# A change to a kernel

A Trainium2 kernel in raw Bass. Each change is traced through the code before it is run; then its result is given, and at the end why.

## The inputs

From the reference program:

~~~python
kernel_name = 'mk_flamingo_gated_d1_seqx_r8_35eb1a'
~~~

The reference program's inputs, by name, type and shape:

~~~text
x: float32 [32, 128, 128]
ctx_1024: float32 [32, 128, 128]
g_xattn: float32 [1]
g_ffn: float32 [1]
L0_ffn_in_proj_w: float32 [384, 128]
L0_ffn_in_proj_b: float32 [384]
L0_ffn_out_proj_w: float32 [128, 128]
L0_ffn_out_proj_b: float32 [128]
L0_ffn_gate_w: float32 [8, 128]
L0_ffn_gate_b: float32 [8]
L0_ffn_expert_w: float32 [8, 128, 128]
L0_ffn_expert_b: float32 [8, 128]
L0_ffn_ln1_w: float32 [128]
L0_ffn_ln1_b: float32 [128]
L0_ffn_ln2_w: float32 [128]
L0_ffn_ln2_b: float32 [128]
~~~

## The kernel

This version passes the check below. Parts that the changes do not touch are left out, as marked.

~~~python
from contextlib import ExitStack
import numpy as np
import concourse.bass as bass
from concourse import mybir
ALU = mybir.AluOpType
ACT = mybir.ActivationFunctionType
AX_X = mybir.AxisListType.X
F32 = mybir.dt.float32
BF16 = mybir.dt.bfloat16
P = 128
B = 32
H = 16
D = P // H
HS = H // 2
NE = 8
HALF = NE // 2
G = 2
W = G * P
GROUPS = B // G
TILES = G * 4
HEADS = 4
# ... lines 22 to 26 left out
STACK = SLOTS + 1
LAG = 13
AV_LAG = LAG + 2
# ... lines 30 to 38 stand in the diff
DRAIN = LAST_TILE + 1
DRAINS = 8
WHOLE = PAIRED // 4 - 2
# ... lines 42 to 44 left out
SCALE = float(D) ** -0.5
EPS = 1e-5
MASKED = -1e30
def gated_block_kernel(nc, x, ctx_in, g_x, g_f, wq_t, wk_t, wv_t, wo_t, bq, bk, bv, bo,
# ... lines 49 to 51 left out
    with es:
        def sb(name, shape, dt=F32):
            return es.enter_context(nc.sbuf_tensor(name, shape, dt))
        def sem(name):
            return es.enter_context(nc.semaphore(name))
        idf = sb("idf", [P, P])
# ... lines 58 to 71 left out
        x_all = sb("x_all", [P, B, P]); c_all = sb("c_all", [P, B, P])
        xn2_all = sb("xn2_all", [P, B, P]); att_all = c_all
        qk = [sb(f"qk{i}", [P, HS, 2, W], BF16) for i in range(RING)]
        krow = sb("krow", [P, W], BF16)
        qrow = [sb(f"qrow{i}", [P, W], BF16) for i in range(2)]
        vaug = [sb(f"vaug{i}", [P, G, H, 48]) for i in range(RING)]
# ... lines 78 to 81 left out
        txr = sb("txr", [P, 2 * W])
        r32 = sb("r32", [P, 2 * W])
        part = [sb(f"part{i}", [P, 2 * PARTS, W], BF16) for i in range(2)]
        nm = [sb(f"nm{i}", [P, H]) for i in range(2)]
        mr = [sb(f"mr{i}", [P, H]) for i in range(2)]
        mst = [[sb(f"mst{y}{i}", [P, P], BF16) for i in range(2)] for y in range(2)]
# ... lines 88 to 94 stand in the diff
        st_bank = [ps(f"st_bank{i}", [P, 512]) for i in range(2)]
        u_bank = [ps(f"u_bank{i}", [P, 512]) for i in range(2)]
        t_bank = ps("t_bank", [P, 512])
        m_bank = ps("m_bank", [P, 512])
        m_bank_b = m_bank[:, :].bitcast(BF16)
        c_idf = sem("identity_loaded"); c_idb = sem("small_identity_loaded"); c_gates = sem("gates_loaded")
        c_tanh = sem("tanh_ready"); c_half = sem("exponent_set"); c_two = sem("expert_bias_zeroed")
        c_mst = sem("max_stacks_set"); c_low = [sem(f"lower_set{i}") for i in range(RING)]; c_val = [sem(f"value_columns_set{i}") for i in range(RING)]
        c_late = sem("later_constants_loaded"); c_l2 = sem("last_norm_gated"); c_w = sem("weights_permuted")
        c_zero = sem("rows_zeroed"); c_mz = sem("max_stacks_zeroed"); c_rows = sem("constant_rows_set"); c_krow = sem("constant_rows_stacked")
        x_in = [sem(f"x_loaded{i}") for i in range(AHEAD)]
        stat = sem("stats"); rstd_s = sem("rstd_steps"); ln = sem("ln_applied"); ln2 = sem("ln_second_applied"); perm = sem("context_permuted")
        rope = sem("rope_steps"); vx = sem("x_values"); vy = sem("y_values")
        tr = sem("transposed"); txr_s = sem("y_inputs_t_copied"); proj = sem("y_qk_projected")
        vproj = sem("y_v_projected"); h0_s = sem("high_parts"); r_s = sem("rests_of_high")
        h1_s = sem("middle_parts"); h2_s = sem("low_parts")
        stk = [sem(f"stacks_written{i}") for i in range(RING)]; sc = sem("scores"); mx = sem("maxima")
# ... lines 112 to 118 stand in the diff
        def in_y(u):
            return GROUPS <= u < UNITS
        def is_seq(q):
            return 0 <= q < SEQS
# ... lines 123 to 128 stand in the diff
        def one(t, q):
            return t[:, q % B, :]
        def stacked(u):
            return 16 * STACK * (u // RING + 1)
        def high_parts(u):
            return u + 1 if u < GROUPS else 2 * (u + 1) - GROUPS
        def rows_done(u):
            return (u + 1) * G if u < GROUPS else GROUPS * G + u - GROUPS + 1
        def row(sp, dst, src, semaphore):
            n = src.shape[0]
            sp.dma_start(dst, src.rearrange("(o n) -> o n", o=1).broadcast_to([dst.shape[0], n])
                         ).then_inc(semaphore, 16)
        def value_columns(engine, i):
            engine.memset(vaug[i][:, :, :, :], 0.0).then_inc(c_low[i], 1)
            engine.wait_ge(c_low[i], 1)
            engine.memset(vaug[i][:, :, :, 16 + D:17 + D], 1.0).then_inc(c_val[i], 1)
        def load_one(queue, u, dst, src):
            queue.dma_start(pair(dst, u), pair(src.rearrange("b s d -> s b d"), u)).then_inc(x_in[u % AHEAD], 16)
# ... lines 147 to 151 left out
        def later_constants(sp, first, end):
# ... lines 153 to 157 left out
            for i in range(first, end):
# ... lines 159 to 167 left out
                elif i == LATER - 1:
                    sp.dma_start(ebs[NE:G * NE, P:W], exp_b).then_inc(c_late, 16)
# ... lines 170 to 183 left out
            return qk[(q // G) % RING][SLOTS:P:8, :, 0, (q % G) * P:(q % G + 1) * P]
        def transposed_bank(m):
# ... lines 186 to 194 stand in the diff
                if 0 <= u < UNITS:
                    if u >= RING:
                        sp.wait_ge(st, (u - RING + 1) * TILES)
                    sp.dma_start(qk[u % RING][SLOTS:P:8, :, 0, :], qrow[in_y(u)][:, :]).then_inc(stk[u % RING], 16)
                    sp.wait_ge(h0_s, high_parts(u))
# ... lines 200 to 205 left out
                if AHEAD <= s + 7 < GROUPS:
# ... lines 207 to 212 left out
            sp.wait_ge(mts_s, SEQS)
            sp.wait_ge(mrow[q % 2], 16 * (q // 2))
            sp.dma_start(max_row(q), mts[q % 2][:, :]).then_inc(mrow[q % 2], 16)
        def pool_attention(pool, early):
            def deviation(u):
                pool.wait_ge(stat, (u + 1) * 4)
                if u >= 2:
                    pool.wait_ge(ln, rows_done(u - 2))
                by = 1.0 / SCALE ** 2 if in_x(u) else 1.0
                pool.tensor_scalar(ve[u % 2][:, :], mv[u % 2][:, :, 1], by, EPS * by,
                                   ALU.mult, ALU.add).then_inc(rstd_s, 1)
                pool.wait_ge(rstd_s, u * 2 + 1)
                pool.tensor_tensor(rstd[u % 2][:, :], ve[u % 2][:, :], mhalf[:, :], ALU.pow).then_inc(rstd_s, 1)
            def second_row(u):
                pool.wait_ge(rstd_s, u * 2 + 2)
                pool.tensor_scalar(one(xn2_all, u * G + 1), one(x_all, u * G + 1), mv[u % 2][:, 1, 0:1],
                                   rstd[u % 2][:, 1:2], ALU.subtract, ALU.mult).then_inc(ln2, 1)
# ... lines 230 to 235 left out
            def rotate(u, step):
# ... lines 237 to 255 left out
            def add_attention_bias(u):
                pool.wait_ge(tr, u + 1)
                pool.tensor_tensor(pair(xn2_all, u), pair(xn2_all, u), bob[:, :].unsqueeze(1).broadcast_to([P, G, P]),
                                   ALU.add).then_inc(biased, 1)
            def middle_part(u):
                pool.wait_ge(r_s, high_parts(u))
                pool.tensor_scalar(part[u % 2][:, 1:2 * PARTS:PARTS, :], r32[:, :].rearrange("c (o t) -> c o t", o=2), 1.0, 0.0,
                                   ALU.mult, ALU.add).then_inc(h1_s, 1)
            def low_part(u):
                pool.wait_ge(h1_s, u + 1)
                pool.tensor_tensor(part[u % 2][:, 2:2 * PARTS:PARTS, :], r32[:, :].rearrange("c (o t) -> c o t", o=2),
                                   part[u % 2][:, 1:2 * PARTS:PARTS, :], ALU.subtract).then_inc(h2_s, 1)
            def max_split(q):
                b = q % 2
                to = mst[q >= B][b][:, :].rearrange("q (half p hs) -> q half p hs", half=2, hs=HS)
# ... lines 271 to 275 left out
                pool.tensor_scalar(to[:, :, 0, :], whole, 1.0, 0.0, ALU.mult, ALU.add).then_inc(ms, 1)
                pool.wait_ge(ms, 4 * q + 1)
                pool.tensor_tensor(rest, whole, to[:, :, 0, :], ALU.subtract).then_inc(ms, 1)
                pool.wait_ge(ms, 4 * q + 2)
# ... lines 280 to 288 stand in the diff
                    pool.wait_ge(c_late, 16 * LATER)
# ... lines 290 to 316 stand in the diff
                    if t == 6:
                        permute_context(s + 3)
# ... lines 319 to 321 stand in the diff
        def pe_attention(pe, early):
            def transpose_inputs(u):
                if in_x(u):
                    pe.wait_ge(ln, (u + 1) * G)
                    pe.wait_ge(perm, u + 1)
                    srcs = [xp[u % 2][:, 0, :], xp[u % 2][:, 1, :], cp[u % 2][:, 0, :], cp[u % 2][:, 1, :]]
# ... lines 328 to 337 stand in the diff
            def project(u):
                pe.wait_ge(txr_s, u - GROUPS + 1)
# ... lines 340 to 348 stand in the diff
                rows = slice(64 * half, 64 * half + 64)
                outs = slice(64 * block, 64 * block + 64)
                to = bank[outs, :].rearrange("p (j k) -> p j k", j=HEADS)[:, :, outs]
                pe.matmul(to, idb[rows, rows], mask[rows, rows].unsqueeze(1).broadcast_to([64, HEADS, 64]),
                          start=True, stop=False, skip_group_check=True)
            def product(bank, n, j, keys_first, quarters):
                u, t = divmod(n, TILES)
# ... lines 356 to 361 left out
                masked = in_y(u)
                for outs in (slice(0, 64), slice(64, P)) if quarters else (slice(0, P),):
                    ins = pe.matmul(to[outs, :], fixed[:, outs], moving,
                                    start=not masked, stop=True, skip_group_check=masked)
                return ins
            def scores(n, m):
# ... lines 368 to 387 left out
                for j in range(HEADS):
                    if n is not None:
                        ins = product(s_bank[n % 2], n, j, False, quarters)
                        if j == HEADS - 1:
                            ins.then_inc(sc, 1)
                    if m is not None:
                        ins = product(st_bank[m % 2], m, j, True, quarters)
                        if j == HEADS - 1:
                            ins.then_inc(st, 1)
            def scores_of_two(m):
# ... lines 398 to 406 left out
                for j in range(HEADS):
                    for half in range(2):
                        ins = product(transposed_bank(m + half), m + half, j, True, True)
                        if j == HEADS - 1:
                            ins.then_inc(st, 1)
            def av(m):
                u, t = divmod(m, TILES)
                b, r, half = t // 4, (t % 4) // 2, t % 2
                pe.wait_ge(ex, m + 1)
                if t == 0:
                    if in_y(u):
                        pe.wait_ge(vy, u - GROUPS + 1)
# ... lines 419 to 425 stand in the diff
                    ins = pe.matmul(u_bank[b][32 * j:32 * j + 32, r * P:(r + 1) * P], v, pt[m % 4][:, j, :],
                                    start=half == 0, stop=half == 1, skip_group_check=True)
                ins.then_inc(av_s, 1)
            def transpose_max(q):
# ... lines 430 to 438 stand in the diff
                    ins = pe.transpose(u_bank[q % 2][:, W + r * P:W + (r + 1) * P], us[q % 2][:, r * P:(r + 1) * P],
                                       idf[:, :])
                ins.then_inc(ut, 1)
            for n in range(FIRST_SLOT, DRAIN):
                s, t = divmod(n, TILES)
                if n == 0:
                    pe.wait_ge(c_krow, 16 * RING)
                    pe.wait_ge(c_idb, 16)
# ... lines 447 to 482 stand in the diff
                if m - 2 < LAST_TILE:
                    av(m - 2)
                    av(m - 1)
        def act_attention(act, early):
            def high_part(u):
                if in_x(u):
                    act.wait_ge(tr, u + 1)
                else:
                    act.wait_ge(proj, u - GROUPS + 1)
                if u >= 2:
                    act.wait_ge(stk[(u - 2) % RING], stacked(u - 2))
                if in_x(u):
                    act.activation(part[u % 2][:, 0:2 * PARTS:PARTS, :],
                                   t_bank[:, :].rearrange("c (o t) -> c o t", o=2), ACT.Copy).then_inc(h0_s, 1)
# ... lines 497 to 500 left out
            def copy_inputs_t(u):
                act.wait_ge(tr, u + 1)
                if u > GROUPS:
                    act.wait_ge(vproj, u - GROUPS)
                act.activation(txr[:, :], t_bank[:, :], ACT.Copy).then_inc(txr_s, 1)
            def values(u):
                act.wait_ge(x_in[u % AHEAD], 32 * (u // AHEAD + 1))
                if u >= RING:
                    act.wait_ge(av_s, (u - RING + 1) * TILES)
                else:
                    act.wait_ge(c_val[u], 1)
                act.activation(vaug[u % RING][:, :, :, 16:16 + D],
                               pair(c_all, u).rearrange("k b (h d) -> k b h d", d=D), ACT.Copy).then_inc(vx, 1)
# ... lines 514 to 519 left out
            def copy_max(q):
# ... lines 521 to 523 left out
                act.activation(mts[q % 2][:, :], m_bank_b[:, 0:P], ACT.Copy).then_inc(mts_s, 1)
                act.wait_ge(mts_s, q + 1)
                act.dma_start(max_row(q), mts[q % 2][:, :]).then_inc(mrow[q % 2], 16)
            def copy_u(q):
                act.wait_ge(av_s, 4 * q + 4)
                if q >= 2:
                    act.wait_ge(ut, q - 1)
                act.activation(us[q % 2][:, :], u_bank[q % 2][:, 0:W], ACT.Copy).then_inc(ucopy, 1)
            for n in range(FIRST_SLOT, DRAIN):
                s, t = divmod(n, TILES)
                if s == LATE_STEP and t == TILES - 1:
                    act.wait_ge(c_late, 16 * LATER)
                    for dst, src, by in ((wqp, wq, SCALE), (wkp, wk, 1.0)):
                        act.activation(dst[:, :].rearrange("i (half d hs) -> i half d hs", half=2, hs=HS),
                                       src[:, :].rearrange("i (d hs half) -> i half d hs", half=2, hs=HS),
# ... lines 539 to 564 stand in the diff
                if m < LAST_TILE:
                    exp(m)
                    exp(m + 1)
                early(n)
        def dve_attention(dve, early):
            def statistics(u):
                if in_x(u):
                    dve.wait_ge(x_in[u % AHEAD], 32 * (u // AHEAD + 1))
                else:
                    dve.wait_ge(res, (u - GROUPS + 1) * G)
                if u >= 2:
                    dve.wait_ge(ln, rows_done(u - 2))
                if in_y(u - 2):
                    dve.wait_ge(ln2, u - 2 - GROUPS + 1)
                for b in range(G):
                    dve.bn_stats(stats[u % 2][:, b, :], one(x_all, u * G + b)).then_inc(stat, 1)
# ... lines 581 to 583 left out
            def normalised(u):
                dve.wait_ge(rstd_s, u * 2 + 2)
                if u >= 2:
                    dve.wait_ge(tr, u - 1)
                for b in range(G):
                    dve.tensor_scalar(xp[u % 2][:, b, :].rearrange("q (x hs) -> q x hs", hs=HS),
                                      one(x_all, u * G + b).rearrange("q (hs x) -> q x hs", hs=HS),
                                      mv[u % 2][:, b, 0:1], rstd[u % 2][:, b:b + 1],
                                      ALU.subtract, ALU.mult).then_inc(ln, 1)
            def first_row(u):
                dve.wait_ge(rstd_s, u * 2 + 2)
                dve.tensor_scalar(one(xn2_all, u * G), one(x_all, u * G), mv[u % 2][:, 0, 0:1],
                                  rstd[u % 2][:, 0:1], ALU.subtract, ALU.mult).then_inc(ln, 1)
            def rest_of_high(u):
                dve.wait_ge(h0_s, high_parts(u))
                if u >= 1:
                    dve.wait_ge(h2_s, u)
                if in_x(u):
                    dve.tensor_tensor(r32[:, :].rearrange("c (o t) -> c o t", o=2),
                                      t_bank[:, :].rearrange("c (o t) -> c o t", o=2),
                                      part[u % 2][:, 0:2 * PARTS:PARTS, :], ALU.subtract).then_inc(r_s, 1)
                else:
                    for o, bias in enumerate((bqsc, bks)):
                        dve.scalar_tensor_tensor(out=r32[:, o * W:(o + 1) * W], in0=t_bank[:, o * W:(o + 1) * W],
                                                 scalar=bias[:, 0:1], in1=part[u % 2][:, PARTS * o, :],
# ... lines 609 to 617 stand in the diff
                q, t = divmod(n, 4)
                r, half = t // 2, t % 2
                dve.wait_ge(sc, n + 1)
                if t == 0 and q >= 2:
                    dve.wait_ge(ms, 4 * (q - 2) + 4)
                first = HS * half + HEADS * r
# ... lines 624 to 645 stand in the diff
                dve.tensor_copy(mts[q % 2][:, :], m_bank_b[:, 0:P]).then_inc(mts_s, 1)
            def copy_u(q):
                dve.wait_ge(av_s, 4 * q + 4)
                dve.wait_ge(ut, q - 1)
                dve.tensor_copy(us[q % 2][:, :], u_bank[q % 2][:, 0:W]).then_inc(ucopy, 1)
            for n in range(FIRST_SLOT, DRAIN):
                s, t = divmod(n, TILES)
                if n == TILES:
                    dve.wait_ge(c_tanh, 1)
                if s == LATE_STEP + 2 and t == 0:
                    dve.wait_ge(c_late, 16 * LATER)
# ... lines 657 to 670 stand in the diff
                    value_columns(dve, 0)
                if n == FIRST_SLOT + TILES + 2:
# ... lines 673 to 687 stand in the diff
                if n == 4 * WHOLE + U_NORM:
                    normalise(WHOLE)
                if d == 0:
                    copy_max(SEQS - 1)
                early(n)
                if d % 2 == 0:
                    copy_u(WHOLE + 1 + d // 2)
                else:
                    normalise(WHOLE + 1 + d // 2)
        def rstd_of(pool, v_in, v_eps, r_out, semaphore, k):
            pool.tensor_scalar(v_eps, v_in, 1.0, EPS, ALU.mult, ALU.add).then_inc(semaphore, 1)
# ... lines 699 to 724 left out
        H1 = 1 + 2 * G
# ... lines 726 to 734 left out
        def logit_columns(g):
            first = 0 if g else W
# ... lines 737 to 751 left out
        def z_pe(pe):
            def transpose_att(g, gc):
                i = gc % 2
                pe.wait_ge(norm, B + (g + 1) * G)
# ... lines 756 to 761 stand in the diff
                    ins = pe.transpose(t_bank[:, b * P:(b + 1) * P], one(att_all, g * G + b), idf[:, :])
                ins.then_inc(z_ot, 1)
            def project(g, gc):
# ... lines 765 to 771 stand in the diff
                    dst = m_bank[:, b * P:(b + 1) * P]
                    ins = pe.matmul(dst, zo_t[i][:, b * P:(b + 1) * P], wo[:, :], start=True, stop=True)
                ins.then_inc(z_proj, 1)
            def transpose_n(g, gc):
# ... lines 776 to 781 stand in the diff
                for b in range(G):
                    ins = pe.transpose(t_bank[:, b * P:(b + 1) * P], zn[i][:, b, :], idf[:, :])
                ins.then_inc(z_nt, 1)
            def logits(g, gc):
                i = gc % 2
                pe.wait_ge(z_x1c, g + 1)
                if gc == 1:
                    pe.wait_ge(norm, SEQS - 1)
                if gc >= 1:
                    pe.wait_ge(z_gate, (g - 1) * GATE + 1)
                    pe.wait_ge(z_gtc, g)
                for b in range(G):
                    ins = pe.matmul(logit_columns(g)[:, b * NE:(b + 1) * NE], zx1t[i][:, b * P:(b + 1) * P], gwt[:, :],
                                    start=True, stop=True)
                ins.then_inc(z_lg, 1)
            def experts(g, gc, k):
# ... lines 798 to 805 left out
                for b in range(G):
                    ins = pe.matmul(e_bank[b][k][:, :], zx1t[i][:, b * P:(b + 1) * P],
# ... lines 808 to 815 left out
            def gated_sum(g, gc):
# ... lines 817 to 825 left out
                for e in range(HALF // 2):
                    ins = pe.matmul(dst.rearrange("q (b d) -> q b d", b=G), idf[:, :], zyp[:, :, e, :],
# ... lines 828 to 838 left out
            def body(s, c):
# ... lines 840 to 851 left out
                if in_z(c, 0):
                    project(s, c)
                if in_z(c, 1):
# ... lines 855 to 872 stand in the diff
                if n == DRAIN + 7:
                    experts(0, 0, 1)
                    transpose_att(2, 2)
                    gates_t(0, 0)
            def steps():
                project(2, 2)
                logits(1, 1)
# ... lines 880 to 882 left out
        def z_act(act):
            def copy_att(g, gc):
# ... lines 885 to 888 left out
                act.activation(zo_t[i][:, :], t_bank[:, 0:W], ACT.Copy).then_inc(z_otc, 1)
            def copy_x1(g, gc):
                i = gc % 2
                act.wait_ge(z_nt, g + 1)
                if gc >= 2:
                    act.wait_ge(z_y[1], g - 1)
                act.activation(zx1t[i][:, :], t_bank[:, 0:W], ACT.Identity, bias=l1bc[:, :],
                               scale=l1wc[:, :]).then_inc(z_x1c, 1)
# ... lines 897 to 903 left out
            def gates_exp(g, gc):
                act.wait_ge(z_gate, g * GATE + 2)
                for b in range(G):
                    ins = act.activation(zp[:, b, :], zl[:, b, :], ACT.Exp, bias=zm[:, b:b + 1])
                ins.then_inc(z_exp, 1)
# ... lines 909 to 914 left out
            def gate_experts(g, gc):
# ... lines 916 to 920 left out
                for b in range(G):
                    for e in range(HALF):
                        ins = act.activation(zyg[:, b, e, :], e_bank[b][1][:, e * P:(e + 1) * P], ACT.Copy,
                                             scale=zg[i][:, b, HALF + e:HALF + e + 1])
                ins.then_inc(z_yg, 1)
            def gate_last_experts(g, gc):
# ... lines 927 to 930 left out
                for e in range(HALF):
                    for b in range(G):
                        ins = act.activation(zyg[:, b, e, :], e_bank[b][1][:, e * P:(e + 1) * P], ACT.Copy,
                                             scale=zg[i][:, b, HALF + e:HALF + e + 1])
                    ins.then_inc(z_yg, 1)
            def body(s, c):
                if in_z(c, 2):
                    gates_exp(s - 2, c - 2)
# ... lines 939 to 946 left out
                if in_z(c, 1):
                    copy_x1(s - 1, c - 1)
# ... lines 949 to 963 stand in the diff
                    copy_gates(0, 0)
                    gate_experts(0, 0)
# ... lines 966 to 975 left out
        def z_dve(dve):
            def attention_sum(g, gc):
                i = gc % 2
                dve.wait_ge(z_proj, g + 1)
                dve.wait_ge(biased, g + 1)
                dve.tensor_tensor(zh[i][:, :, :], m_bank[:, 0:W].rearrange("q (b d) -> q b d", b=G),
                                  zpair(xn2_all, g), ALU.add).then_inc(z_h, 1)
                dve.wait_ge(z_h, g * H1 + 1)
                for b in range(G):
                    dve.bn_stats(zst[i][:, b, :], zh[i][:, b, :]).then_inc(z_h, 1)
                dve.wait_ge(z_h, g * H1 + 1 + G)
                for b in range(G):
                    dve.bn_aggr(zmv[i][:, b, :], zst[i][:, b, :]).then_inc(z_h, 1)
            def normalise1(g, gc):
                i = gc % 2
                dve.wait_ge(z_rs, (g + 1) * 2)
                if gc >= 2:
                    dve.wait_ge(z_nt, g - 1)
                    dve.wait_ge(z_x1, (g - 2) * 2 + 1)
                for b in range(G):
                    dve.tensor_scalar(zn[i][:, b, :], zh[i][:, b, :], zmv[i][:, b, 0:1], zrs[i][:, b:b + 1],
                                      ALU.subtract, ALU.mult).then_inc(z_n, 1)
# ... lines 998 to 1076 left out
            def body(s, c):
# ... lines 1078 to 1083 left out
                if in_z(c, 1):
                    normalise1(s - 1, c - 1)
                if in_z(c, 2):
                    experts(s - 2, c - 2)
                if in_z(c, 0):
                    attention_sum(s, c)
                if in_z(c, 3):
                    all_experts(s - 3, c - 3)
                    if s - 3 == LAST - 1:
                        weigh(LAST - 1)
                    if s - 3 == LAST:
                        close(LAST - 1)
# ... lines 1096 to 1111 stand in the diff
            def steps():
                attention_sum(2, 2)
                z_steps(body)
            return early, steps
        def z_pool(pool):
            def x1(g, gc):
                i = gc % 2
                pool.wait_ge(z_n, (g + 1) * G)
                pool.tensor_tensor(zw[:, :, :], zn[i][:, :, :], l1w[:, :].unsqueeze(1).broadcast_to([P, G, P]),
                                   ALU.mult).then_inc(z_x1, 1)
                pool.wait_ge(z_x1, g * 2 + 1)
                if gc >= 2:
                    pool.wait_ge(z_acc, (g - 2) * ACC + G)
                pool.tensor_tensor(zx1[i][:, :, :], zw[:, :, :], l1b[:, :].unsqueeze(1).broadcast_to([P, G, P]),
                                   ALU.add).then_inc(z_x1, 1)
# ... lines 1127 to 1138 left out
            def factor1(g, gc):
                i = gc % 2
                pool.wait_ge(z_h, (g + 1) * H1)
                if gc >= 2:
                    pool.wait_ge(z_n, (g - 1) * G)
                rstd_of(pool, zmv[i][:, :, 1], zve[i][:, :], zrs[i][:, :], z_rs, g * 2)
# ... lines 1145 to 1154 left out
            def body(s, c):
# ... lines 1156 to 1163 left out
                if in_z(c, 0):
                    factor1(s, c)
                if in_z(c, 3) and s - 3 < LAST:
                    factor2(s - 3, c - 3)
            def early(n):
                if n == DRAIN - 18:
                    for t in (l2w, l2b):
                        pool.tensor_scalar(t[:, :], t[:, :], tg[:, 1:2], 0.0, ALU.mult, ALU.add).then_inc(c_l2, 1)
                    pool.wait_ge(c_l2, 2)
                g = n - DRAIN + 17
# ... lines 1174 to 1186 stand in the diff
                z_steps(body)
            return early, steps
# ... lines 1189 to 1192 left out
        def _(sp):
            load_one(sp, 0, x_all, x)
            sp.dma_start(idf[:, :], ident).then_inc(c_idf, 16)
            load_one(sp, 1, x_all, x)
# ... lines 1197 to 1286 left out
~~~

## The check

Each version is built for the chip and then run in the instruction-level simulator with its race detector on. The run must end, and the outputs must be finite and agree with the reference within bounds. A version can fail by a data race, a semaphore race, a deadlock, NaN or inf, wrong values, a read of memory that it has not written, or a refusal by the build. The simulator fills memory that was never written with NaN and refuses most reads of bytes that still belong to an earlier tile.

## Change 1, to the kernel above

~~~diff
--- before.py
+++ after.py
@@ -30,9 +30,12 @@
 U_COPY = AV_LAG + 4
 U_TURN = U_COPY + 1
 U_NORM = U_COPY + 2
-U_ADD = U_COPY + 3
+PAIR_TURN = TILES + AV_LAG + 2
+PAIR_NORM = PAIR_TURN + 1
+PAIR_ADD = PAIR_TURN + 2
 UNITS = 2 * GROUPS
 SEQS = UNITS * G
+APART = SEQS - 6
 LAST_TILE = UNITS * TILES
 FIRST_SLOT = -3 * TILES
 PAIRED = LAST_TILE + 1 - LAG
@@ -88,7 +91,7 @@
         mts = [sb(f"mts{i}", [P, P], BF16) for i in range(2)]
         pt = [sb(f"pt{i}", [P, HEADS, P]) for i in range(4)]
         us = [sb(f"us{i}", [P, W]) for i in range(2)]
-        rec = [sb(f"rec{i}", [P, H]) for i in range(2)]; ao = [sb(f"ao{i}", [P, P]) for i in range(2)]
+        rec = [sb(f"rec{i}", [P, H]) for i in range(2)]; ao = [sb(f"ao{i}", [P, G, P]) for i in range(2)]; recs = sb("recs", [P, G * H])
         def ps(name, shape, dt=F32):
             return es.enter_context(nc.psum_tensor(name, shape, dt))
         s_bank = [ps(f"s_bank{i}", [P, 512]) for i in range(2)]
@@ -112,7 +115,7 @@
         ms = sem("max_split_steps"); mt = sem("max_transposed"); mts_s = sem("max_t_copied")
         mrow = [sem(f"max_rows_written{b}") for b in range(2)]
         st = sem("scores_t"); ex = sem("exponentials"); av_s = sem("av")
-        ucopy = sem("u_copied"); ut = sem("u_transposed"); rec_s = sem("reciprocal"); norm = sem("normalised")
+        ucopy = sem("u_copied"); ut = sem("u_transposed"); rec_s = sem("reciprocal"); recs_s = sem("pair_reciprocals"); norm = sem("normalised")
         res = sem("x_residual_added"); biased = sem("attention_bias_added")
         def in_x(u):
             return 0 <= u < GROUPS
@@ -123,6 +126,9 @@
         def seq_at(n, delay):
             q, r = divmod(n - delay, 4)
             return q if r == 0 and is_seq(q) else None
+        def turned_unit(n, delay):
+            v, r = divmod(n - delay, TILES)
+            return v if r == 0 and 0 <= v < APART // G else None
         def pair(t, u):
             g = u % GROUPS
             return t[:, g * G:(g + 1) * G, :]
@@ -186,9 +192,9 @@
             if m < PAIRED:
                 return st_bank[m % 2]
             return (s_bank, st_bank)[(m - PAIRED) // 2 % 2][m % 2]
-        def seq_between(n, delay):
+        def seq_between(n, delay, first):
             q = seq_at(n, delay)
-            return q if q is not None and q <= WHOLE else None
+            return q if q is not None and first <= q <= WHOLE else None
         def sp_attention(sp):
             for s in range(FIRST_SLOT // TILES, UNITS):
                 u = s + 2
@@ -280,9 +286,9 @@
                 pool.tensor_scalar(to[:, :, 1, :], rest, 1.0, 0.0, ALU.mult, ALU.add).then_inc(ms, 1)
                 pool.wait_ge(ms, 4 * q + 3)
                 pool.tensor_tensor(to[:, :, 2, :], rest, to[:, :, 1, :], ALU.subtract).then_inc(ms, 1)
-            def add_residual(q):
-                pool.wait_ge(norm, q + 1)
-                pool.tensor_tensor(one(x_all, q), one(x_all, q), ao[q % 2][:, :], ALU.add).then_inc(res, 1)
+            def add_residual(v):
+                pool.wait_ge(norm, (v + 1) * G)
+                pool.tensor_tensor(pair(x_all, v), pair(x_all, v), ao[v % 2][:, :, :], ALU.add).then_inc(res, G)
             for n in range(FIRST_SLOT, DRAIN):
                 s, t = divmod(n, TILES)
                 if s == LATE_STEP + 1 and t == 0:
@@ -290,27 +296,14 @@
                 q = seq_at(n, 4)
                 if q is not None:
                     max_split(q)
-                q = seq_at(n, U_ADD)
-                if q is not None and q < B:
-                    add_residual(q)
-                if in_y(s + 3):
+                v = turned_unit(n, PAIR_ADD)
+                if v is not None and in_x(v):
+                    add_residual(v)
+                if 0 <= s + 1 < UNITS:
+                    if t == 0:
+                        middle_part(s + 1)
                     if t == 1:
-                        second_row(s + 3)
-                        rotate(s + 3, 0)
-                    if t == 2:
-                        rotate(s + 3, 1)
-                        rotate(s + 3, 2)
-                if 0 <= s + 2 < UNITS:
-                    if t == (4 if in_x(s + 2) else 5):
-                        middle_part(s + 2)
-                    if t == (5 if in_x(s + 2) else 6):
-                        low_part(s + 2)
-                if in_y(s + 2) and t == 3:
-                    add_attention_bias(s + 2)
-                if in_y(s + 3) and t == 5:
-                    rotate(s + 3, 3)
-                if in_y(s + 4) and t == 7:
-                    deviation(s + 4)
+                        low_part(s + 1)
                 if in_x(s + 3):
                     if t == 5:
                         deviation(s + 3)
@@ -319,6 +312,20 @@
                 early(n)
             for n in range(DRAIN, DRAIN + DRAINS):
                 early(n)
+                if in_y(s + 4) and t == 5:
+                    deviation(s + 4)
+                if in_y(s + 3):
+                    if t == 2:
+                        second_row(s + 3)
+                    if t == 3:
+                        rotate(s + 3, 0)
+                    if t == 5:
+                        rotate(s + 3, 1)
+                        rotate(s + 3, 2)
+                    if t == 6:
+                        rotate(s + 3, 3)
+                if in_y(s + 2) and t == 7:
+                    add_attention_bias(s + 2)
         def pe_attention(pe, early):
             def transpose_inputs(u):
                 if in_x(u):
@@ -328,10 +335,10 @@
                 else:
                     pe.wait_ge(rope, (u - GROUPS + 1) * 4)
                     srcs = [xr[:, 0, :], xr[:, 1, :], one(xn2_all, u * G), one(xn2_all, u * G + 1)]
-                if u > GROUPS:
-                    pe.wait_ge(vy, u - GROUPS)
-                elif u >= 1:
+                if u >= 1:
                     pe.wait_ge(r_s, high_parts(u - 1))
+                if u >= 5:
+                    pe.wait_ge(norm, (u - 4) * G)
                 for i, a in enumerate(srcs):
                     ins = pe.transpose(t_bank[:, i * P:(i + 1) * P], a, idf[:, :])
                 ins.then_inc(tr, 1)
@@ -340,9 +347,9 @@
                 pe.matmul(t_bank[:, 0:W], wqp[:, :], txr[:, 0:W], start=True, stop=True)
                 pe.matmul(t_bank[:, W:2 * W], wkp[:, :], txr[:, 0:W], start=True, stop=True).then_inc(proj, 1)
             def project_v(u):
-                pe.wait_ge(r_s, high_parts(u))
-                for b in range(G):
-                    ins = pe.matmul(t_bank[:, b * P:(b + 1) * P], txr[:, (G + b) * P:(G + b + 1) * P], wv[:, :],
+                pe.wait_ge(mts_s, (u - 2) * G)
+                for b in range(G):
+                    ins = pe.matmul(m_bank[:, W + b * P:W + (b + 1) * P], txr[:, (G + b) * P:(G + b + 1) * P], wv[:, :],
                                     start=True, stop=True)
                 ins.then_inc(vproj, 1)
             def triangle(bank, mask, block, half):
@@ -419,7 +426,11 @@
                     else:
                         pe.wait_ge(vx, u + 1)
                 if t % 4 == 0 and m >= TILES:
-                    pe.wait_ge(norm, m // 4 - 1)
+                    q = m // 4 - G
+                    if q < APART:
+                        pe.wait_ge(ucopy, q + 1)
+                    else:
+                        pe.wait_ge(norm, q + 1)
                 for j in range(HEADS):
                     h = 2 * (HEADS * r + j) + half
                     v = vaug[u % RING][:, b, h, 16 * (1 - half):16 * (1 - half) + 32]
@@ -430,9 +441,20 @@
                 pe.wait_ge(ms, 4 * q + 4)
                 if q >= 1:
                     pe.wait_ge(mts_s, q)
-                if q >= SEQS - 2:
-                    pe.wait_ge(z_h, (q - SEQS + 2) * H1 + 1)
+                if SEQS - 3 <= q < SEQS - 1:
+                    pe.wait_ge(z_h, (q - SEQS + 3) * H1 + 1)
+                if q % G == 1 and in_y((q + 3) // G):
+                    pe.wait_ge(vy, (q + 3) // G - GROUPS + 1)
                 pe.transpose(m_bank_b[:, 0:P], mst[q >= B][q % 2][:, :], idb[:, :]).then_inc(mt, 1)
+            def transpose_pair(v):
+                pe.wait_ge(ucopy, (v + 1) * G)
+                pe.wait_ge(r_s, high_parts(min(v + 4, UNITS - 1)))
+                if v == APART // G - 1:
+                    pe.wait_ge(z_otc, 2)
+                for b in range(G):
+                    for r in range(2):
+                        ins = pe.transpose(t_bank[:, b * W + r * P:b * W + (r + 1) * P], us[b][:, r * P:(r + 1) * P], idf[:, :])
+                    ins.then_inc(ut, 1)
             def transpose_u(q):
                 pe.wait_ge(ucopy, q + 1)
                 for r in range(2):
@@ -447,36 +469,35 @@
                 if s == LATE_STEP + 2 and t == 0:
                     pe.wait_ge(c_late, 16 * LATER)
                     pe.wait_ge(c_w, 3)
-                q = seq_at(n, 6)
-                if q is not None:
-                    transpose_max(q)
                 tile_n = n if 0 <= n < LAST_TILE else None
                 tile_m = n - LAG if 0 <= n - LAG < LAST_TILE else None
                 if tile_n is not None or tile_m is not None:
                     scores(tile_n, tile_m)
                 if 0 <= n - AV_LAG < LAST_TILE:
                     av(n - AV_LAG)
-                q = seq_between(n, U_TURN)
+                v = turned_unit(n, PAIR_TURN)
+                if v is not None:
+                    transpose_pair(v)
+                q = seq_between(n, U_TURN, APART)
                 if q is not None:
                     transpose_u(q)
-                if in_x(s + 2) and t == 1:
+                if (in_x(s + 2) and t == 5) or (in_y(s + 2) and t == 4):
                     transpose_inputs(s + 2)
-                if in_y(s + 2):
-                    if t == 0:
-                        transpose_inputs(s + 2)
-                    if t == 2:
-                        project(s + 2)
-                    if t == 5:
-                        project_v(s + 2)
+                if in_y(s + 2) and t == 5:
+                    project(s + 2)
+                    project_v(s + 2)
+                q = seq_at(n, 5)
+                if q is not None:
+                    transpose_max(q)
                 early(n)
             for d in range(DRAINS):
                 n, m = DRAIN + d, PAIRED + 2 * d
                 if m < LAST_TILE:
                     scores_of_two(m)
+                if n == 4 * WHOLE + U_TURN:
+                    transpose_u(WHOLE)
                 if d == 0:
                     transpose_max(SEQS - 1)
-                if n == 4 * WHOLE + U_TURN:
-                    transpose_u(WHOLE)
                 early(n)
                 if d % 2 == 1:
                     transpose_u(WHOLE + 1 + d // 2)
@@ -539,26 +560,25 @@
                                        ACT.Copy, scale=by).then_inc(c_w, 1)
                     act.activation(bqsc[:, :], bqs[:, :], ACT.Copy, scale=SCALE).then_inc(c_w, 1)
                     act.wait_ge(c_w, 3)
+                if in_x(s + 2) and t == 6:
+                    high_part(s + 2)
+                if in_y(s + 2) and t == 5:
+                    copy_inputs_t(s + 2)
                 q = seq_at(n, 6)
                 if q is not None:
                     copy_max(q)
                 if 0 <= n - LAG < LAST_TILE:
                     exp(n - LAG)
-                q = seq_between(n, U_COPY)
+                q = seq_between(n, U_COPY, 0)
                 if q is not None:
                     copy_u(q)
                 if in_x(s) and t == 4:
                     values(s)
-                if in_x(s + 2) and t == 2:
-                    high_part(s + 2)
-                if s + 2 == 0 and t == 4:
+                if s + 1 == 0 and t == 1:
                     act.wait_ge(h1_s, 1)
                     stack_parts(act, 0, 1)
-                if in_y(s + 2):
-                    if t == 1:
-                        copy_inputs_t(s + 2)
-                    if t == 3:
-                        high_part(s + 2)
+                if in_y(s + 2) and t == 6:
+                    high_part(s + 2)
                 early(n)
             for n in range(DRAIN, DRAIN + DRAINS):
                 m = PAIRED + 2 * (n - DRAIN)
@@ -609,9 +629,10 @@
                                                  op0=ALU.add, op1=ALU.subtract).then_inc(r_s, 1)
             def values(u):
                 dve.wait_ge(vproj, u - GROUPS + 1)
+                dve.wait_ge(mts_s, (u - 2) * G + 1)
                 dve.wait_ge(av_s, (u - RING + 1) * TILES)
                 dve.tensor_tensor(vaug[u % RING][:, :, :, 16:16 + D],
-                                  t_bank[:, 0:W].rearrange("k (b h d) -> k b h d", b=G, d=D),
+                                  m_bank[:, W:2 * W].rearrange("k (b h d) -> k b h d", b=G, d=D),
                                   bvb[:, :].rearrange("k (h d) -> k h d", d=D).unsqueeze(1)
                                   .broadcast_to([P, G, H, D]), ALU.add).then_inc(vy, 1)
             def maxima(n):
@@ -624,22 +645,32 @@
                 dve.tensor_reduce(nm[q % 2][:, first:first + HEADS],
                                   s_bank[n % 2][:, :].rearrange("q (j k) -> q j k", j=HEADS),
                                   AX_X, ALU.max, negate=True).then_inc(mx, 1)
+            def normalise_pair(v):
+                view = t_bank[:, :].rearrange("q (h w) -> q h w", w=16)
+                dve.wait_ge(ut, (v + 1) * G)
+                if v >= 1:
+                    dve.wait_ge(norm, v * G)
+                dve.reciprocal(recs[:, :], view[:, :, D]).then_inc(recs_s, 1)
+                dve.wait_ge(recs_s, v + 1)
+                rb = recs[:, :].unsqueeze(2).broadcast_to([P, G * H, D])
+                if in_y(v):
+                    dve.tensor_tensor(pair(att_all, v).rearrange("q b (h d) -> q (b h) d", d=D),
+                                      view[:, :, 0:D], rb, ALU.mult).then_inc(norm, G)
+                else:
+                    if v >= 2:
+                        dve.wait_ge(res, (v - 1) * G)
+                    dve.scalar_tensor_tensor(out=ao[v % 2][:, :, :].rearrange("q b (h d) -> q (b h) d", d=D),
+                                             in0=view[:, :, 0:D], scalar=tg[:, 0:1], in1=rb,
+                                             op0=ALU.mult, op1=ALU.mult).then_inc(norm, G)
             def normalise(q):
                 b = q % 2
                 view = u_bank[b][:, W:2 * W].rearrange("q (h w) -> q h w", w=16)
                 dve.wait_ge(ut, q + 1)
                 dve.reciprocal(rec[b][:, :], view[:, :, D]).then_inc(rec_s, 1)
-                dve.wait_ge(rec_s, q + 1)
+                dve.wait_ge(rec_s, q - APART + 1)
                 rb = rec[b][:, :].unsqueeze(2).broadcast_to([P, H, D])
-                if q >= B:
-                    dve.tensor_tensor(one(att_all, q).rearrange("q (h d) -> q h d", d=D),
-                                      view[:, :, 0:D], rb, ALU.mult).then_inc(norm, 1)
-                else:
-                    if q >= 2:
-                        dve.wait_ge(res, q - 1)
-                    dve.scalar_tensor_tensor(out=ao[b][:, :].rearrange("q (h d) -> q h d", d=D),
-                                             in0=view[:, :, 0:D], scalar=tg[:, 0:1], in1=rb,
-                                             op0=ALU.mult, op1=ALU.mult).then_inc(norm, 1)
+                dve.tensor_tensor(one(att_all, q).rearrange("q (h d) -> q h d", d=D),
+                                  view[:, :, 0:D], rb, ALU.mult).then_inc(norm, 1)
             def copy_max(q):
                 dve.wait_ge(mt, q + 1)
                 dve.wait_ge(mrow[q % 2], 16 * (q // 2))
@@ -657,14 +688,16 @@
                     dve.wait_ge(c_w, 3)
                 if 0 <= n < LAST_TILE:
                     maxima(n)
-                q = seq_between(n, U_NORM)
+                q = seq_between(n, U_NORM, APART)
                 if q is not None:
                     normalise(q)
-                if in_x(s + 2):
-                    if t == 0:
-                        normalised(s + 2)
-                    if t == 3:
-                        rest_of_high(s + 2)
+                v = turned_unit(n, PAIR_NORM)
+                if v is not None:
+                    normalise_pair(v)
+                if in_x(s + 2) and t == 0:
+                    normalised(s + 2)
+                if 0 <= s + 2 < UNITS and t == 7:
+                    rest_of_high(s + 2)
                 if in_x(s + 3) and t == 4:
                     statistics(s + 3)
                 if n == FIRST_SLOT + 5:
@@ -673,15 +706,12 @@
                     value_columns(dve, 1)
                 if n == FIRST_SLOT + 2 * TILES + 2:
                     value_columns(dve, 2)
-                if in_y(s + 4) and t == 5:
+                if in_y(s + 4) and t == 4:
                     statistics(s + 4)
+                if in_y(s + 1) and t == 0:
+                    values(s + 1)
                 if in_y(s + 3) and t == 1:
                     first_row(s + 3)
-                if in_y(s + 2):
-                    if t == 4:
-                        rest_of_high(s + 2)
-                    if t == 7:
-                        values(s + 2)
                 early(n)
             for d in range(DRAINS):
                 n = DRAIN + d
@@ -756,6 +786,7 @@
                 if gc == 0:
                     pe.wait_ge(vy, GROUPS)
                     pe.wait_ge(r_s, high_parts(UNITS - 1))
+                    pe.wait_ge(norm, APART - G)
                 if gc >= 2:
                     pe.wait_ge(z_x1c, g - 1)
                 for b in range(G):
@@ -765,7 +796,7 @@
                 i = gc % 2
                 pe.wait_ge(z_otc, g + 1)
                 if gc <= 2:
-                    pe.wait_ge(mts_s, min(SEQS - 2 + gc, SEQS))
+                    pe.wait_ge(mts_s, SEQS - 3 + gc if gc < 2 else SEQS)
                 if gc >= 1:
                     pe.wait_ge(z_h, (g - 1) * H1 + 1)
                 for b in range(G):
@@ -776,6 +807,8 @@
                 i = gc % 2
                 pe.wait_ge(z_n, (g + 1) * G)
                 pe.wait_ge(z_otc, min(g + 2, GROUPS) if g != 1 else 2)
+                if gc == 0:
+                    pe.wait_ge(norm, APART)
                 if gc == 1:
                     pe.wait_ge(z_x1c, 1)
                     pe.wait_ge(z_gate, 1)
@@ -855,18 +888,18 @@
                     logits(s - 1, c - 1)
                     experts(s - 1, c - 1, 0)
             def early(n):
+                if n == DRAIN - 14:
+                    transpose_att(0, 0)
+                if n == DRAIN - 12:
+                    transpose_att(1, 1)
                 if n == DRAIN - 10:
-                    transpose_att(0, 0)
+                    project(0, 0)
                 if n == DRAIN - 6:
-                    project(0, 0)
-                if n == DRAIN - 5:
-                    transpose_att(1, 1)
+                    project(1, 1)
+                    transpose_n(0, 0)
+                if n == DRAIN - 4:
+                    logits(0, 0)
                 if n == DRAIN - 2:
-                    transpose_n(0, 0)
-                    project(1, 1)
-                if n == DRAIN:
-                    logits(0, 0)
-                if n == DRAIN + 2:
                     transpose_n(1, 1)
                 if n == DRAIN + 6:
                     experts(0, 0, 0)
@@ -949,15 +982,15 @@
                 if in_z(c, 2) and s - 2 < LAST:
                     gate_experts(s - 2, c - 2)
             def early(n):
-                if n == DRAIN - 9:
+                if n == DRAIN - 13:
                     copy_att(0, 0)
-                if n == DRAIN - 4:
+                if n == DRAIN - 11:
                     copy_att(1, 1)
+                if n == DRAIN - 5:
+                    copy_x1(0, 0)
+                if n == DRAIN - 2:
+                    gates_exp(0, 0)
                 if n == DRAIN - 1:
-                    copy_x1(0, 0)
-                if n == DRAIN + 2:
-                    gates_exp(0, 0)
-                if n == DRAIN + 3:
                     copy_x1(1, 1)
                 if n == DRAIN + 7:
                     copy_att(2, 2)
@@ -1096,16 +1129,16 @@
                         weigh(LAST)
                         close(LAST)
             def early(n):
+                if n == DRAIN - 9:
+                    attention_sum(0, 0)
+                if n == DRAIN - 7:
+                    normalise1(0, 0)
                 if n == DRAIN - 5:
-                    attention_sum(0, 0)
+                    attention_sum(1, 1)
                 if n == DRAIN - 3:
-                    normalise1(0, 0)
-                if n == DRAIN - 1:
-                    attention_sum(1, 1)
-                if n == DRAIN + 1:
                     shift_logits(0, 0)
                     normalise1(1, 1)
-                if n == DRAIN + 4:
+                if n == DRAIN:
                     gating(0, 0)
                 if n == DRAIN + 6:
                     experts(0, 0)
@@ -1174,13 +1207,13 @@
                 if 0 <= g < GROUPS:
                     pool.tensor_tensor(zpair(x_all, g), zpair(x_all, g), l2b[:, :].unsqueeze(1).broadcast_to([P, G, P]),
                                        ALU.add).then_inc(z_xb, 1)
+                if n == DRAIN - 8:
+                    factor1(0, 0)
+                if n == DRAIN - 6:
+                    x1(0, 0)
                 if n == DRAIN - 4:
-                    factor1(0, 0)
+                    factor1(1, 1)
                 if n == DRAIN - 2:
-                    x1(0, 0)
-                if n == DRAIN:
-                    factor1(1, 1)
-                if n == DRAIN + 2:
                     x1(1, 1)
             def steps():
                 factor1(2, 2)
~~~

### Trace

1. Hunks in order.
- Constants: `U_ADD` goes; `PAIR_TURN`, `PAIR_NORM`, `PAIR_ADD` and `APART = SEQS - 6` arrive.
- Buffers: `ao` becomes [P, G, P]; `recs` is [P, 32]; semaphore `recs_s` is new.
- Helpers: `turned_unit` is new; `seq_between` takes a lower bound.
- Pool: `add_residual` works per unit; `middle_part` and `low_part` move to s + 1; all the y-unit calls leave the slot loop and a rewritten block appears after `for n in range(DRAIN, DRAIN + DRAINS): early(n)`.
- PE: `transpose_inputs` waits on `r_s` and `norm`; `project_v` writes m_bank columns W to 2W; `av` waits on `ucopy`; `transpose_max` waits change; `transpose_pair` writes t_bank; slots are reordered.
- ACT: `high_part`, `copy_inputs_t` and `stack_parts` move.
- DVE: `values` reads m_bank; `normalise_pair` is new; `normalise` covers only q >= APART; slots move.
- z stage: waits on `norm` and `mts_s` change, and the early slots shift.

2. Numbers: B = 32, G = 2, GROUPS = 16, UNITS = 32, SEQS = 64, TILES = 8. APART = 58, LAG = 13, AV_LAG = 15. PAIR_TURN = 25, PAIR_NORM = 26, PAIR_ADD = 27. LAST_TILE = 256, DRAIN = 257. `turned_unit` serves v = 0..28, which covers sequences 0..57; `normalise` and `transpose_u` take 58 on.

3. t_bank sharing in the x units. `transpose_inputs(u)` runs at s = u - 2, t = 5, and `transpose_pair(v)` at n = 8v + 25, so s = v + 3, t = 1. At s = 3: pair 0 is turned at t = 1 after `pe.wait_ge(r_s, high_parts(min(v + 4, UNITS - 1)))`, which is r_s >= 5, given by unit 4 at s = 2, t = 7. DVE normalises it at t = 2, and `transpose_inputs(5)` at t = 5 waits `norm, (u - 4) * G` = 2. Does ACT still read the bank when pair 0 is written? Its `high_part(4)` is ordered by `dve.wait_ge(h0_s, high_parts(u))` before r_s rises. The bank changes hands under waits.

4. `us` and `u_bank`. `copy_u(q)` for q >= 2 waits ut >= q - 1. `transpose_pair` raises ut once per b, so pair 0 brings ut to 2 and frees both buffers. `copy_u(2)` needs ut 1, and its slot is 4 * 2 + 19 = 27, after the turn slot 25. `av` of m = 8 waits `ucopy` >= 1, and copy_u(0) is in slot 19. No early cycle here.

5. `normalise_pair` operands. `recs` is [P, 32] and the t_bank view [P, 32, 16] gives column D = 8 for each head. Each instruction has one PSUM tensor input, and the multiplies also an SBUF broadcast. `recs_s` >= v + 1 orders the reciprocal before its use, and `norm` >= v * G orders the previous reader before the overwrite. `ao[v % 2]` is guarded by res >= (v - 1) * G, and `add_residual` raises res by G. These hold.

6. `part` and `r32` in the x units. For unit 0 the slots are: transpose n = -11, high -10, rest -9, middle -8 (s = -1, t = 0), low -7. ACT's `stack_parts(act, 0, 1)` at s = -1, t = 1 waits h1_s 1, issued by Pool one slot earlier. `rest_of_high(u)` waits h2_s >= u before overwriting r32. No cycle.

7. Pool's y-unit calls. Where does the new block stand? The diff prints it like this:
`for n in range(DRAIN, DRAIN + DRAINS):`
`    early(n)`
`    if in_y(s + 4) and t == 5:`
`        deviation(s + 4)`
The `if` has the indentation of `early(n)`, so it is in the body of the drain loop. That loop assigns only n. Its s and t are left from the last trip of the main loop: n = 256, `divmod(256, 8)` gives s = 32, t = 0. In all eight drain trips `in_y(36)`, `in_y(35)` and `in_y(34)` test against UNITS = 32 and are False. The t tests (5, 2, 3, 5, 6, 7) are False at t = 0 as well. The block emits no instruction.

8. Does something else in Pool's stream issue them? The old calls `second_row(s + 3)`, `rotate(s + 3, ...)`, `add_attention_bias(s + 2)` and `deviation(s + 4)` are all removed. What remains of the main loop is the `c_late` wait, `max_split`, `add_residual`, the middle and low parts, `if in_x(s + 3): if t == 5: deviation(s + 3)`, `permute_context` and `early(n)`. The hunks cover old lines 290 to 316 and 319 to 324, and the kernel prints 317 and 318, so no line of this part is hidden. `in_x(s + 3)` limits `deviation` to u = 0..15. The visible part of z_pool's `early` does only z work and has no access to the local function `deviation`.

9. Semaphore count. Each `deviation` raises `rstd_s` twice, so Pool stops at 32. DVE at s = 12, t = 4 runs `statistics(16)`, waiting res >= 2, which pair 0's `add_residual` supplies in slot 27. At s = 13, t = 1 (n = 105), DVE issues `first_row(16)`: `dve.wait_ge(rstd_s, u * 2 + 2)` needs 34. The only increments of `rstd_s` are in `deviation`, so the wait is never met.

10. What follows. DVE's queue is strict FIFO, so `maxima` from slot 106 on are never run, and `sc`-driven work, `mx`, `ms` and the exponentials stall. Independently, `transpose_inputs(16)` at s = 14 on PE waits `rope` >= 4, which only the absent `rotate` calls produce. `attention_sum` waits `biased`, which only the absent `add_attention_bias` raises. The engines halt with no one able to raise the semaphores.

11. Could another fault be met before slot 105? In the x phase m_bank holds only the max transposes, since `project_v` starts with unit 16. `transpose_max(q)` waits `mts_s` >= q, so the copied bank is free. Its `vy` wait needs `in_y((q + 3) // G)`, so q = 29 at the earliest, at n = 121, beyond the stall. No printed operand breaks a build rule, and SBUF growth is about 1.1 KiB per partition (1024 bytes for `ao`, 128 for `recs`). The remaining new y and z orders come later than the stall. The lines of `stack_parts`, `scores` and part of `sp_attention` are left out.

12. Weighing. The unissued y-unit Pool work is certain on every schedule and the earliest fault found. DVE will wait for `rstd_s` 34 while it stays at 32. Forecast: the run stops in a deadlock, before any output is compared.

Verdict before the run: it deadlocks (chance of passing: 2 in 100).

### Result

The version deadlocked.

~~~text
DeadlockException: Deadlock detected!
simulate(): machine quiescent with 7 timeline(s) still parked — deadlock:
  Core 0: DVE is stuck at I-11085 (TensorScalarPtr, kernel.py:615): rstd_steps (Sem127) is 32 and must be >= 34. Everything found on this core that adds to it has run; PL I-983 (TensorTensor, kernel.py:231) is the last in program order.
  Core 0: PL is stuck at I-1001 (EventSemaphore, just before kernel.py:291): normalised (Sem160) is 20 and must be >= 22. DVE I-11093 (TensorScalarPtr, kernel.py:662) would add 2, but comes 5 instructions after I-11085, where DVE is stuck; 24 more instructions would add to it.
  Core 0: PE is stuck at I-3598 (EventSemaphore, just before kernel.py:371): maxima (Sem147) is 106 and must be >= 107. DVE I-11087 (TensorReduce, kernel.py:645) would add 1, but comes 1 instruction after I-11085, where DVE is stuck; 149 more instructions would add to it.
  Core 0: ACT is stuck at I-9217 (EventSemaphore, just before kernel.py:539): scores_t (Sem153) is 95 and must be >= 96. PE I-3606 (Matmult, kernel.py:371) would add 1, but comes 8 instructions after I-3598, where PE is stuck; 160 more instructions would add to it.
  Core 0: SP is stuck at I-300 (DMACopy, kernel.py:204): scores_t (Sem153) is 95 and must be >= 96. PE I-3606 (Matmult, kernel.py:371) would add 1, but comes 8 instructions after I-3598, where PE is stuck; 160 more instructions would add to it.
~~~

## Trying a fix

Steps 7 to 9 found this fault: DVE's `first_row(16)` wait for rstd_steps (Sem127) 34 against 32 is the one Pool's absent `deviation(16)` should satisfy. The repair must issue all the y-unit calls inside the slot loop, after the x-unit `deviation`, because deviations 15 and 16 share slot 101.

~~~diff
--- before.py
+++ after.py
@@ -310,7 +310,4 @@
                     if t == 6:
                         permute_context(s + 3)
-                early(n)
-            for n in range(DRAIN, DRAIN + DRAINS):
-                early(n)
                 if in_y(s + 4) and t == 5:
                     deviation(s + 4)
@@ -327,4 +324,7 @@
                 if in_y(s + 2) and t == 7:
                     add_attention_bias(s + 2)
+                early(n)
+            for n in range(DRAIN, DRAIN + DRAINS):
+                early(n)
         def pe_attention(pe, early):
             def transpose_inputs(u):
~~~

Pool now issues `deviation(16)` in slot 101, right after `deviation(15)`, so rstd_steps reaches 34 before DVE's slot 105; the rotations precede the transpose of slot 116. The y units and the early z slots run for the first time, so a hidden race or cycle may show. The left-out waits of `rotate` and the bank of the logits are the main doubt; the printed waits for m_bank and t_bank come out in order. Chance of passing: 84 in 100.

The patched version failed with a data race.

~~~text
PsumBankConflict: PSUM bank conflict (core 0): PE WRITE(t_bank) and the earlier Activation READ(t_bank) both use PSUM bank 6, partitions 0-31, and nothing orders them: the earlier instruction is Activation instruction #501 and engine PE is only synchronized with Activation instructions through #498. Two engines may not access one 2048-byte PSUM bank within the same 32-partition quadrant at the same time, reads included and whether or not their bytes overlap (here partitions 0-127 on Activation and 0-127 on PE): the bank is one single-ported RAM per partition and the hardware does not arbitrate. On trn2 the NEFF runs to completion and NRT reports TRAINIUM_NC_ERROR_TYPE_PSUM_COLLISION (NRT_EXEC_COMPLETED_WITH_ERR, code 1004), a colliding read can return corrupted data and a colliding Activation or DVE write is mostly dropped; measured for every pairing of a PE write, an Activation read or write and a DVE read or write in one block, clean across quadrants and across banks. Order the two with a semaphore wait, or put them on different banks. (neuron-cc's scheduler fences such pairs, in a
~~~

### A second try, on top of the first

The first fault is gone: no deadlock is reported, and a PSUM race that it hid now shows. The message, printed cut, names a PE write of t_bank beside the earlier Activation read #501, with PE synchronized only through #498. The likely pair is `copy_att(0, 0)` in slot 244 (`DRAIN - 13`) and `transpose_att(1, 1)` in slot 245. For gc 1 `transpose_att` waits only `norm` 36. Before the change `project(0, 0)`, whose first wait is `z_otc` 1, stood before that transpose; the change moved the transpose to `DRAIN - 12` and left the projection at `DRAIN - 10`. `av(230)` in slot 245 waits `ex` 231, from slot 243, so it does not cover the copy. A repair can supply `z_otc` 1 before the transpose; a wait there keeps the new slots. `transpose_pair(28)` already waits `z_otc` 2.

~~~diff
--- before.py
+++ after.py
@@ -788,4 +788,6 @@
                     pe.wait_ge(r_s, high_parts(UNITS - 1))
                     pe.wait_ge(norm, APART - G)
+                if gc == 1:
+                    pe.wait_ge(z_otc, 1)
                 if gc >= 2:
                     pe.wait_ge(z_x1c, g - 1)
~~~

The wait orders the only read of t_bank that `transpose_att(1, 1)` could overtake. It cannot close a cycle: `copy_att(0, 0)` needs `transpose_att(0, 0)` of slot 243 and ACT work whose PE producers precede slot 245. The later users of t_bank wait for `z_otc` 2, `norm` 58 or `z_x1c`. The remaining risk is another early z step whose order rested on the old slots, chiefly the logits, whose bank is in left-out lines. Chance of passing: 83 in 100.

The patched version passed the check.

The pass shows that both patches together give the check no fault; it was not run on a chip. The wait cures the race and keeps the new slots. The first forecast's "the printed waits for m_bank and t_bank come out in order" was false for `transpose_att(1, 1)`. In "left the projection at `DRAIN - 10`", the change had moved it there from `DRAIN - 6`.

## Why change 1 failed

Two rules decide the case. The first comes from the code: an `if` belongs to the loop whose indentation it has, and a wait for a count needs increments that are in the program. Before the change the y-unit calls stood in Pool's slot loop, which assigns both `s` and `t`. A chip would hang too: the increments are not in the program, and the Trainium skill's page on debugging hangs names unsatisfiable semaphore waits as a cause.

The second rule is stated on the Trainium skill's PSUM page: two engines may not access one bank within the same quadrant at once, and the hardware does not arbitrate. A PE write therefore needs an order after ACT's read of the bank. Program order on PE used to bring it, through the `z_otc` wait in `project(0, 0)`; no wait of `transpose_att(1, 1)` itself did.

The trace in hindsight. The forecast was right, and by the real cause: steps 7 to 9 decided it, and they hold. Step 10's claim that `rope` rises only through `rotate` rests on left-out lines, though nothing depends on it. PE was in fact parked earlier, on the wait for maxima, before `transpose_inputs(16)`. Step 11 left the shifted y and z orders untraced after the stall. The second run found one of them unordered, the copy and transpose of t_bank in the z stage, and the patched version passed with that order supplied.

To carry over. When a change moves calls within per-slot loops, check which loop's indentation they land in and whether that loop assigns every variable their conditions test. Then count the increments that remain against every wait on the affected semaphore. When it reorders calls on one engine, check which waits of the earlier call the later one relied on.
